# A change to a kernel

A Trainium2 kernel in raw Bass. Each change is traced through the code before it is run; then its result is given, and at the end why.

## The inputs

From the reference program:

~~~python
kernel_name = 'mk_xattn_ffn_d2_seqx_r4_4503e3'
~~~

The reference program's inputs, by name, type and shape:

~~~text
x: float32 [2, 512, 512]
ctx_2048: float32 [2, 1024, 512]
L0_ffn_gate_w: float32 [8, 512]
L0_ffn_w1: float32 [8, 512, 1024]
L0_ffn_w2: float32 [8, 1024, 512]
L0_ffn_w3: float32 [8, 512, 1024]
L1_xattn_Wq: float32 [512, 512]
L1_xattn_bq: float32 [512]
L1_xattn_Wkv: float32 [512, 1024]
L1_xattn_bkv: float32 [1024]
L1_xattn_Wp: float32 [512, 512]
L1_xattn_bp: float32 [512]
L1_ffn_w_gate: float32 [2048, 512]
L1_ffn_w_up: float32 [2048, 512]
L1_ffn_w_down: float32 [512, 2048]
L1_ffn_ln_weight: float32 [2048]
~~~

## The kernel

This version passes the check below. Parts that the changes do not touch are left out, as marked.

~~~python
from contextlib import ExitStack
import concourse.bass as bass
from concourse import mybir
F32 = mybir.dt.float32
BF16 = mybir.dt.bfloat16
F16 = mybir.dt.float16
I16 = mybir.dt.int16
I32 = mybir.dt.int32
U8 = mybir.dt.uint8
ALU = mybir.AluOpType
ACT = mybir.ActivationFunctionType
X = mybir.AxisListType.X
BYTES = {F32: 4, I32: 4, BF16: 2, F16: 2, I16: 2, U8: 1}
P = 128
B, SQ, SK, D = 2, 512, 1024, 512
H, HD = 16, 32
T = B * SQ
NT = T // P
NC = B * SK // P
KC = D // P
E, EH = 8, 1024
EC = EH // P
SLOTS = 2 * T // P + E - 1
FI = 2048
FC = FI // P
UNITS = B * H
QT, KT = SQ // P, SK // P
# ... lines 28 to 35 left out
K2 = 2 * HD
MAGIC = 12582912.0
# ... lines 38 to 42 left out
V_STEPS = 5
# ... lines 44 to 54 stand in the diff
    pairs = max((n - 3) // 2, 0)
    if pairs:
        with eng.Fori(1, pairs + 1) as i:
            body(2 * i, 0, i, False, False)
            body(2 * i + 1, 1, i, False, False)
    for u in range(2 + 2 * pairs, n):
        body(u, u % 2, u // 2, False, u == n - 1)
# ... lines 62 to 69 left out
def program(nc, x, ctx_in, gate_w, w1, w2, w3, Wq, bq, Wkv, bkv, Wp, bp, w_gate, w_up, w_down, ln_w, out, stop=99):
    with ExitStack() as stack:
        def sem(name):
            return stack.enter_context(nc.semaphore(name))
        ARENA = 207 * 1024
        arena = stack.enter_context(nc.sbuf_tensor("arena", [P, ARENA], U8))
        scores = stack.enter_context(nc.psum_tensor("scores", [P, 4 * 512], F32))
        bank4 = stack.enter_context(nc.psum_tensor("bank4", [P, 512], F32))
        bank5 = stack.enter_context(nc.psum_tensor("bank5", [P, 512], F32))
        bank6 = stack.enter_context(nc.psum_tensor("bank6", [P, 512], F32))
        bank7 = stack.enter_context(nc.psum_tensor("bank7", [P, 512], F32))
        class Region:
            def __init__(self, start, end=ARENA):
                self.at, self.end = start, end
            def take(self, dtype, *shape):
                n = BYTES[dtype]
                for s in shape:
                    n *= s
                view = arena[:, self.at:self.at + n].bitcast(dtype)
                self.at += (n + 31) // 32 * 32
                assert self.at <= self.end, "the region is full"
                names = "abcdef"[:len(shape)]
                if len(shape) > 1:
                    sizes = {names[i]: shape[i] for i in range(len(shape))}
                    view = view.rearrange(f"p ({' '.join(names)}) -> p {' '.join(names)}", **sizes)
                return view
# ... lines 96 to 101 stand in the diff
        vint = keep.take(BF16, NC, D)
        svrow = keep.take(F32, D)
        idf = keep.take(F32, P)
        idb = keep.take(BF16, P)
# ... lines 106 to 110 left out
        iota_s = keep.take(F32, SLOTS + 1)
        stats = keep.take(F32, NT, 6)
# ... lines 113 to 119 stand in the diff
        wkv_loaded = sem("wkv_loaded")
        ctx_loaded = [sem(f"ctx_loaded{a}") for a in range(2)]
# ... lines 122 to 129 stand in the diff
        ones_set = sem("ones_set")
        v_step, vmax_ready = sem("v_step"), sem("vmax_ready")
        rk = Region(base)
# ... lines 133 to 139 left out
        kf, kx, kr, kd, kqr = (rk.take(F32, H, HD) for _ in range(5))
        kam, ks, kinv = (rk.take(F32, H) for _ in range(3))
# ... lines 142 to 147 stand in the diff
        kst = [ra.take(BF16, KT, KROW) for _ in range(2)]
        vst = [ra.take(BF16, KT, KROW) for _ in range(2)]
        qst = [ra.take(BF16, QT, QROW) for _ in range(2)]
        kA = [ra.take(BF16, SK) for _ in range(2)]
        kC = [ra.take(BF16, SK) for _ in range(2)]
        qA = [ra.take(BF16, SQ) for _ in range(2)]
        qC = [ra.take(BF16, SQ) for _ in range(2)]
        oatt = ra.take(F32, B, H, QT, HD)
        xn0 = oatt.rearrange("p b h t d -> p (b h t d)").rearrange("p (t d) -> p t d", t=NT)
        qr = Region(ra.at).take(F32, NT, D)
        eP = ra.take(F32, NP)
# ... lines 159 to 166 stand in the diff
        wbuf = [(rm.take(F32, 2, KC, EH), rm.take(F32, EC, D)) for _ in range(2)]
        xsin = [rm.take(F32, D) for _ in range(2)]
        xsT = [rm.take(F32, KC, P) for _ in range(2)]
        sg = rm.take(F32, EH)
# ... lines 171 to 189 stand in the diff
        xn3 = rq.take(F32, NT, D)
        XT3 = rq.take(F32, KC, T)
# ... lines 192 to 207 left out
        pT = [rq.take(BF16, NC, P) for _ in range(2)]
        rsum = [rq.take(F32, NT) for _ in range(2)]
# ... lines 210 to 215 stand in the diff
        xT4 = rf.take(BF16, KC, T)
        wT = [rf.take(BF16, KC, FI) for _ in range(2)]
# ... lines 218 to 232 stand in the diff
        hqr = rg.take(BF16, FI)
        hqT = rg.take(BF16, FC, P)
        def context_parts(u):
# ... lines 236 to 241 stand in the diff
            return col.rearrange("p (n o) -> p n o", o=1).broadcast_to([P] + shape)
# ... lines 243 to 250 left out
        ka_ready, kc_ready, q_ready, m_ready = (sem(n) for n in ("ka_ready", "kc_ready", "q_ready", "m_ready"))
        smax_done, max_done, m_step = sem("smax_done"), sem("max_done"), sem("m_step")
# ... lines 253 to 257 left out
        gw_turned, gwT_ready = sem("gw_turned"), sem("gwT_ready")
# ... lines 259 to 265 stand in the diff
        up_done, silu_done, h_done = sem("up_done"), sem("silu_done"), sem("h_done")
        h_turned, hT0_ready, hT1_ready = sem("h_turned"), sem("hT0_ready"), sem("hT1_ready")
        y_done, y_ready = sem("y_done"), sem("y_ready")
        y_stored = [sem(f"y_stored{a}") for a in range(2)]
# ... lines 270 to 277 left out
        s_done, s_read, bias_ready = sem("s_done"), sem("s_read"), sem("bias_ready")
# ... lines 279 to 286 stand in the diff
            sem(n) for n in ("gu_done", "fsilu_done", "fh_done", "fsq_done", "fy_done"))
# ... lines 288 to 293 left out
        def _(sp):
            def load_ctx(u, a, k, first, last):
                if past(u, 2):
                    sp.wait_ge(ctx_turned, at(u - 2))
# ... lines 298 to 303 stand in the diff
            sp.wait_ge(qrow_ready, 1)
# ... lines 305 to 324 left out
            for s in range(SLOTS):
                sp.dma_start(xs_d[s * P:(s + 1) * P, :], zero).then_inc(xs_zeroed, 16)
            sp.wait_ge(r_step, R_STEPS)
            with sp.register("expert") as expert:
# ... lines 329 to 344 stand in the diff
                    sp.wait_ge(fout_done, at(t))
                    sp.dma_start(out_t[:, t, :], xres[:, t, :]).then_inc(stored, 16)
# ... lines 347 to 352 stand in the diff
            sp.dma_start(bp_row, bp.partition_broadcast(P)).then_inc(wp_loaded, 16)
# ... lines 354 to 362 left out
            if stop < 5:
# ... lines 364 to 366 left out
# ... lines 367 to 379 stand in the diff
            sp.wait_ge(stored, 16 * NT)
        @block.gpsimd
        def _(pool):
# ... lines 383 to 403 left out
            def store_k(u, a, k, first, last):
                pool.wait_ge(kT_ready, 2 * u + 2)
                pool.dma_start(kst_d[:, :, bass.ds(u * P, P)].rearrange("h r n -> r h n"), kTbuf[a][0:K3]).then_inc(kst_stored[a], 16)
# ... lines 407 to 417 stand in the diff
            pool.memset(zero, 0.0).then_inc(zero_made, 1)
            pool.wait_ge(r_step, R_STEPS)
            pool.wait_ge(xs_zeroed, 16 * SLOTS)
# ... lines 421 to 435 stand in the diff
                pool.wait_ge(qT_ready, 2 * u + 2)
                pool.dma_start(qst_d[:, :, bass.ds(u * P, P)].rearrange("h r n -> r h n"), qTbuf[a][0:K3]).then_inc(qst_stored[a], 16)
            sweep(pool, NT, store_q)
            def stage_v(u, a, k, first, last):
# ... lines 440 to 443 left out
                pool.tensor_copy(vhead[a], vint[:, :, bass.ds(u * HD, HD)]).then_inc(v_staged, 1)
# ... lines 445 to 453 stand in the diff
            def turn_k(u, a):
# ... lines 455 to 457 left out
                for g, bank in enumerate((bank4, bank5)):
                    view = bank[:].bitcast(BF16)
# ... lines 460 to 492 left out
            sweep(pe, NC, kv_tile)
# ... lines 494 to 499 stand in the diff
                view = bank6[:].bitcast(BF16)
                for t in range(KT):
                    ins = pe.transpose(view[:, t * P:(t + 1) * P], kst[a][:, t, 0:P], idb)
                ins.then_inc(k0_turned, 1)
            def turn_queries(u, a, k):
                pe.wait_ge(q_staged[a], 16 * (k + 1))
                pe.wait_ge(ka_ready, at(u))
                view = bank6[:].bitcast(BF16)
                for t in range(QT):
                    pe.transpose(view[:, t * P:(t + 1) * P], qst[a][:, t, HD:HD + P], idb)
                for t in range(QT):
                    ins = pe.transpose(view[0:K2, SQ + t * P:SQ + (t + 1) * P], qst[a][:, t, 0:K2], idb)
                ins.then_inc(q_turned, 1)
            def smax(u, b, t):
                s = 1024 * (t % 2)
                if t == 0:
                    pe.wait_ge(q_ready, 2 * u + 1)
                if past(u, 1) or t >= 2:
                    pe.wait_ge(max_done, QT * u + t - 1)
                q = qA[b][:, t * P:(t + 1) * P]
                pe.matmul(scores[:, s:s + 512], q, kA[b][:, 0:512], start=True, stop=True)
                n = (t + 1) * P
# ... lines 522 to 532 stand in the diff
                    pe.wait_ge(kc_ready, at(u))
                    pe.wait_ge(m_ready, at(u))
                if not (first and k < 2):
                    pe.wait_ge(exp_done, KT * u + k - 1)
                else:
                    pe.wait_ge(kT_ready, 2 * NC)
                bank = (bank4, bank5)[k % 2]
# ... lines 540 to 546 stand in the diff
            def pv(u, a, k, r, first):
                if k == 0:
                    pe.wait_ge(v_in[a], 16 * (r + 1))
                    if not first:
                        pe.wait_ge(rl_done, at(u - 1))
                if k % 2 == 0:
                    pe.wait_ge(p2_done, 4 * u + k // 2 + 1)
                    pe.wait_ge(p1_done, 4 * u + k // 2 + 1)
                for t in range(max(0, k - HALF), QT):
                    c = OFF[k] + (t * P - (SQ - WID[k]))
                    for part in (p1, p2):
                        ins = pe.matmul(bank7[:, t * 97:t * 97 + 97], part[:, c:c + P], vst[a][:, k, HD:HD + 97],
                                        start=(k == 0 and t == 0 and part is p1), stop=(k == KT - 1 and t == QT - 1 and part is p2),
                                        skip_group_check=True)
                if k == KT - 1:
# ... lines 562 to 587 stand in the diff
            pe.wait_ge(ones_set, 3)
# ... lines 589 to 594 stand in the diff
            pe.wait_ge(gw_loaded, 16)
            pe.wait_ge(m_ready, UNITS)
            pe.wait_ge(exp_done, UNITS * KT)
# ... lines 598 to 731 left out
            for t in range(NT):
# ... lines 733 to 738 left out
                bank = (bank4, bank5)[t % 2]
# ... lines 740 to 743 left out
            for t in range(NT):
                pe.wait_ge(oT_ready, at(t))
                bank = (bank6, bank7)[t % 2]
                if t >= 2:
                    pe.wait_ge(o_added, 2 * (t - 2) + 1)
                for c in range(KC):
                    ins = pe.matmul(bank[:, :], XT3[:, c, t * P:(t + 1) * P], wp_sb[:, c, :], start=c == 0, stop=c == KC - 1)
# ... lines 751 to 773 stand in the diff
# ... lines 774 to 777 left out
                view = bank[:].bitcast(BF16)
# ... lines 779 to 811 left out
        def _(act):
# ... lines 813 to 849 left out
            def std(n):
                act.wait_ge(ln_var, n)
                act.activation(std0, ln_t[:, 0], ACT.Sqrt).then_inc(ln_std, 1)
            std(1)
            for b in range(B):
                act.wait_ge(ln_step, LN_STEPS - NT + (b + 1) * QT)
                rows = xn0[:, b * QT:(b + 1) * QT].rearrange("p t (h d) -> p t h d", h=H)
# ... lines 857 to 860 left out
                act.activation(parts[:, :, :, 1], qr[:, b * QT:(b + 1) * QT].rearrange("p t (h d) -> p t h d", h=H), ACT.Copy).then_inc(qs2, 1)
            def copy_keys(u, b):
                act.wait_ge(k0_turned, at(u))
# ... lines 864 to 870 stand in the diff
                    for j in (2 * g, 2 * g + 1):
                        if j == 2 * g and not first:
# ... lines 873 to 880 stand in the diff
                    s, e = OFF[2 * g], OFF[2 * g + 1] + WID[2 * g + 1]
# ... lines 882 to 890 stand in the diff
            def copy_rows(dst, turned, ready, banks):
# ... lines 892 to 898 left out
            def slot(u, a, k, first, last):
# ... lines 900 to 905 left out
                act.activation(hT[:, 0:4].rearrange("p c n -> p (c n)"), bank4[:, :], ACT.Copy).then_inc(hT0_ready, 1)
                if past(u, 2):
# ... lines 908 to 913 stand in the diff
                return
            std(3)
# ... lines 916 to 941 left out
            sweep(act, H, a1_head)
# ... lines 943 to 960 stand in the diff
                               ACT.Copy).then_inc(x4T_ready, 1)
# ... lines 962 to 979 left out
        def _(dve):
            def kv_tile(u, a, k, first, last):
# ... lines 982 to 985 left out
                dve.tensor_tensor(by_head(cr), by_head(cin[a]), parts[:, :, 0], ALU.subtract).then_inc(cr_done, 1)
                dve.wait_ge(k_proj, at(u))
                if first:
# ... lines 989 to 1004 stand in the diff
                dve.wait_ge(c2_done, at(u))
                dve.tensor_tensor(parts[:, :, 3], by_head(cr), parts[:, :, 1], ALU.subtract).then_inc(c3_done, 1)
                dve.wait_ge(kq1_done, at(u))
                dve.wait_ge(kd_done, at(u))
                dve.tensor_tensor(kqr, kd, krow[a][:, :, 0], ALU.subtract).then_inc(kqr_done, 1)
# ... lines 1010 to 1016 stand in the diff
# ... lines 1017 to 1019 left out
            dve.reciprocal(vinv, svrow).then_inc(v_step, 1)
            dve.wait_ge(v_step, 3)
# ... lines 1022 to 1027 stand in the diff
                            lambda: dve.tensor_tensor(tmp[:, 2], var, tmp[:, 1], ALU.mult),
                            lambda: dve.tensor_tensor(tmp[:, 3], tmp[:, 2], std, ALU.add),
# ... lines 1030 to 1076 left out
            def copy_keys(u, b):
                dve.wait_ge(ka_ready, at(u))
                dve.tensor_copy(kC[b][0:K2], kA[b][0:K2]).then_inc(kc_ready, 1)
            def copy_q(u, b):
                dve.wait_ge(q_turned, at(u))
                dve.tensor_copy(qA[b], bank6[:].bitcast(BF16)[:, 0:SQ]).then_inc(q_ready, 1)
                dve.tensor_copy(qC[b][0:K2], bank6[:].bitcast(BF16)[0:K2, SQ:2 * SQ]).then_inc(q_ready, 1)
            def take_max(u, t):
                s = 1024 * (t % 2)
                dve.wait_ge(smax_done, QT * u + t + 1)
                dve.reduce_max(mx[:, t:t + 1], scores[:, s:s + 512 + (t + 1) * P], X).then_inc(max_done, 1)
            def split_m(u, first):
                dve.wait_ge(max_done, QT * u + QT)
# ... lines 1090 to 1101 stand in the diff
                dve.tensor_tensor(p2[:, s:e], eP[:, s:e], p1[:, s:e], ALU.subtract).then_inc(p2_done, 1)
            def finish_unit(u, first):
# ... lines 1104 to 1111 left out
                dve.tensor_tensor(oatt.rearrange("p b h t d -> p (b h) t d")[:, bass.ds(u, 1)].rearrange("p u t d -> p (u t) d"),
# ... lines 1113 to 1143 stand in the diff
                dve.tensor_tensor(by_head(xres[:, t]), by_head(xres[:, t]), oatt[:, t // QT, :, t % QT], ALU.add).then_inc(att_added, 1)
# ... lines 1145 to 1203 left out
            def slot(u, a, k, first, last):
# ... lines 1205 to 1213 left out
                dve.tensor_copy(hT[:, 4:8].rearrange("p c n -> p (c n)"), bank5[:, :]).then_inc(hT1_ready, 1)
# ... lines 1215 to 1221 stand in the diff
                    dve.scalar_tensor_tensor(xres[:, t], grow[2 * t + j], r1[8 + j][:, t:t + 1], xres[:, t], ALU.mult, ALU.add).then_inc(moe_added, 1)
# ... lines 1223 to 1293 left out
            if stop < 5:
# ... lines 1295 to 1321 stand in the diff
            def s(ins):
                nonlocal n
                ins.then_inc(f_step, 1)
                n += 1
                dve.wait_ge(f_step, n)
            s(dve.tensor_reduce(am4, xn4, X, ALU.max, apply_absolute_value=True))
            s(dve.tensor_scalar(sx4, am4, 1e-5, None, ALU.max))
            s(dve.reciprocal(sr4, sx4))
# ... lines 1330 to 1336 stand in the diff
            for t in range(NT):
# ... lines 1338 to 1364 left out
            s(dve.tensor_tensor(fsm[:, 7], fsm[:, 1], hm, ALU.mult))
# ... lines 1366 to 1372 stand in the diff
            for t in range(NT):
                dve.tensor_scalar(hball[:, t], hball[:, t], fsm[:, 10, t:t + 1], MAGIC, ALU.mult, ALU.add).then_inc(f2_step, 1)
# ... lines 1375 to 1383 left out
def kernel(**inputs):
# ... lines 1385 to 1389 left out
    for name in _INS:
        a = np.ascontiguousarray(inputs[name])
        arrays[f"in_{name}"] = a
        args.append(nc.dram_tensor(f"in_{name}", a.shape, mybir.dt.from_np(a.dtype), kind="ExternalInput").ap())
    args.append(nc.dram_tensor("out_0", (B, SQ, D), F32, kind="ExternalOutput").ap())
    program(nc, *args)
    return run_bass_kernel_spmd(nc, [arrays], core_ids=[0]).results[0]["out_0"]
~~~

## The check

Each version is built for the chip and then run in the instruction-level simulator with its race detector on. The run must end, and the outputs must be finite and agree with the reference within bounds. A version can fail by a data race, a semaphore race, a deadlock, NaN or inf, wrong values, a read of memory that it has not written, or a refusal by the build. The simulator fills memory that was never written with NaN and refuses most reads of bytes that still belong to an earlier tile. The race detector takes semaphore waits and drains, with what follows from them, as order. Queue order serves between TensorE's matmuls and transposes, except in the row-tile case below; on another engine it does not order a compute instruction's write after an earlier compute instruction's read, whatever the distance. It also counts as data races, when nothing orders them, two engines on one PSUM bank and 32-partition quadrant, reads included; two matmuls from different row tiles of one tiling mode into one bank and quadrant; and two Pool instructions in which different Q7 cores both read or both write the same 16 partitions, the cores being counted from each operand's start partition. A wait on an engine's compute instruction covers its earlier compute instructions. Most reads of SBUF or PSUM bytes last written under another tensor's name are refused, padding included.

## Change 1, to the kernel above

~~~diff
--- before.py
+++ after.py
@@ -44,11 +44,13 @@
 LN_STEPS = 3 * NT + 6
 R_ASSIGNED, R_STEPS = 17, 36
 F_STEPS_Q = 7 + 2 * NT
-FW_GROUPS = 2 * FC + 2 * KC
+FW_GROUPS = 3 * FC * KC // 8
 def at(u):
     return u + 1
 def past(u, n):
     return not isinstance(u, int) or u >= n
+def within(u, n):
+    return not isinstance(u, int) or u < n
 def sweep(eng, n, body):
     for u in range(2):
         body(u, u, 0, u == 0, u == n - 1)
@@ -96,6 +98,7 @@
         kst_d = nc.dram_tensor("kst_d", (H, K3, B * SK), BF16, kind="Internal").ap()
         qst_d = nc.dram_tensor("qst_d", (H, K3, T), BF16, kind="Internal").ap()
         xs_d = nc.dram_tensor("xs_d", (SLOTS * P, D), F32, kind="Internal").ap()
+        tern_d = nc.dram_tensor("tern_d", (3, P, FI * D // P), BF16, kind="Internal").ap()
         ys_d = nc.dram_tensor("ys_d", (SLOTS * P, D), F32, kind="Internal").ap()
         keep = Region(0)
         xres = keep.take(F32, NT, D)
@@ -113,7 +116,8 @@
         mv = keep.take(F32, NT, 2)
         std0 = keep.take(F32, NT)
         ln_t = keep.take(F32, 6, NT)
-        small = keep.take(F32, 64)
+        wsums = keep.take(F32, NC, 3)
+        wst = keep.take(F32, 5, 3)
         base = keep.at
         consts_made = sem("consts_made")
         x_loaded = [sem(f"x_loaded{b}") for b in range(B)]
@@ -122,8 +126,7 @@
         ctx_turned, ctxT_ready = sem("ctx_turned"), sem("ctxT_ready")
         c1_done, cr_done, c2_done, c3_done = (sem(n) for n in ("c1_done", "cr_done", "c2_done", "c3_done"))
         k_proj, v_proj, kf_done, vf_done = (sem(n) for n in ("k_proj", "v_proj", "kf_done", "vf_done"))
-        kam_done, ks_done, kinv_done, kx_done, kr_done, kd_done = (
-            sem(n) for n in ("kam_done", "ks_done", "kinv_done", "kx_done", "kr_done", "kd_done"))
+        k_step, kd_done = sem("k_step"), sem("kd_done")
         kq1_done, kqr_done, kq2_done, krow_ready = (sem(n) for n in ("kq1_done", "kqr_done", "kq2_done", "krow_ready"))
         k_turned, kT_ready = sem("k_turned"), sem("kT_ready")
         kst_stored = [sem(f"kst_stored{a}") for a in range(2)]
@@ -142,6 +145,7 @@
         krow = [rk.take(BF16, H, 3, HD) for _ in range(2)]
         kTbuf = [rk.take(BF16, H, P) for _ in range(2)]
         vf = rk.take(F32, NC, D)
+        wpiece = [rk.take(F32, 3, D) for _ in range(2)]
         vam = kf.rearrange("p a b -> p (a b)")
         ra = Region(after_kvrow)
         qrow = ra.take(BF16, B, H, QT, QROW)
@@ -159,8 +163,7 @@
         p1 = ra.take(F16, NP)
         p2 = ra.take(F16, NP)
         mx = ra.take(F32, QT)
-        mr = ra.take(F32, QT)
-        mparts = ra.take(BF16, QT, 4)
+        mparts = ra.take(BF16, QT, 2)
         osum = ra.take(F32, QT, HD)
         rl = ra.take(F32, QT)
         rm = Region(base)
@@ -171,19 +174,25 @@
         hb = rm.take(F32, EH)
         hT = rm.take(F32, EC, P)
         yb = [rm.take(F32, D) for _ in range(2)]
+        posi = rm.take(I32, 2, NT)
+        slot_e = rm.take(I32, SLOTS + 1)
+        r1 = [rm.take(F32, NT) for _ in range(10)]
+        m_mark = rm.at
         xn = rm.take(F32, NT, D)
         XT = rm.take(F32, KC, T)
         gw = rm.take(F32, D)
         gwT = rm.take(F32, KC, E)
         zero = rm.take(F32, D)
         r8 = [rm.take(F32, NT, E) for _ in range(12)]
-        r1 = [rm.take(F32, NT) for _ in range(10)]
         asg = rm.take(BF16, NT, E)
         te = [rm.take(F32, E) for _ in range(6)]
-        posi = rm.take(I32, 2, NT)
         cmp = rm.take(F32, SLOTS + 1, E)
         slot_f = rm.take(F32, SLOTS + 1)
-        slot_e = rm.take(I32, SLOTS + 1)
+        rw = Region(m_mark)
+        WCOLS = 4 * D
+        wchunk = [rw.take(F32, WCOLS) for _ in range(2)]
+        above, below = (rw.take(BF16, WCOLS) for _ in range(2))
+        tern = [rw.take(BF16, WCOLS) for _ in range(2)]
         gath = Region(base)
         grow = [gath.take(F32, D) for _ in range(2 * NT)]
         rq = Region(base)
@@ -210,6 +219,7 @@
         rrec = rq.take(F32, NT)
         otmp = rq.take(F32, NT, HD)
         oh = rq.take(F32, NT, D)
+        frow = [rq.take(BF16, FC, D) for _ in range(2)]
         rf = Region(base)
         xn4 = rf.take(F32, NT, D)
         xq4 = rf.take(BF16, NT, D)
@@ -218,15 +228,11 @@
         wdT = rf.take(BF16, FC, D)
         lnw = rf.take(F32, FI)
         am4, sx4, sr4 = (rf.take(F32, NT) for _ in range(3))
-        wsum = rf.take(F32, FC)
-        wst = rf.take(F32, 12)
         gscale = rf.take(F32, 2, NT)
         ssq = rf.take(F32, NT)
         fsm = rf.take(F32, 12, NT)
         f_mark = rf.at
-        wld = rf.take(F32, FC, D)
-        wtmp = rf.take(F32, 2, FC // 2, D)
-        wint = rf.take(BF16, FC, D)
+        frow.append(rf.take(BF16, FC, D))
         rg = Region(f_mark)
         hball = rg.take(F32, NT, FI)
         sgb = rg.take(F32, FI)
@@ -236,6 +242,7 @@
             rows = kvrow.rearrange("p b h t c -> p b h (t c)")
             view = rows[:, bass.ds(u // KT, 1), :, bass.ds((u % KT) * KROW, KBLK * HD)]
             return view.rearrange("p b h (c d) -> p (b h) c d", d=HD)
+        w_rows = [w_gate, w_up, w_down.rearrange("o (c n) -> (o c) n", n=D)]
         def by_head(row):
             return row.rearrange("p (h d) -> p h d", h=H)
         def each(col, shape):
@@ -259,7 +266,7 @@
         xn_turned, xT_ready, logits_done = sem("xn_turned"), sem("xT_ready"), sem("logits_done")
         r_step, r_exp, ranks_done = sem("r_step"), sem("r_exp"), sem("ranks_done")
         scattered = sem("scattered")
-        gathered = [sem(f"gathered{t}") for t in range(NT)]
+        gathered = [sem(f"gathered{t}") for t in range(NT // 2)]
         w_loaded = [sem(f"w_loaded{a}") for a in range(2)]
         xs_loaded = [sem(f"xs_loaded{a}") for a in range(2)]
         xs_turned, xsT_ready = sem("xs_turned"), sem("xsT_ready")
@@ -279,8 +286,12 @@
         p_ready, p_turned, pT_lo, pT_hi = (sem(n) for n in ("p_ready", "p_turned", "pT_lo", "pT_hi"))
         av_done, a_post = sem("av_done"), sem("a_post")
         o_turned, oT_ready, o_proj, o_added = (sem(n) for n in ("o_turned", "oT_ready", "o_proj", "o_added"))
-        fw_loaded, lnw_loaded = sem("fw_loaded"), sem("lnw_loaded")
-        fw_step, fw_sum, fw_all, fw_int = (sem(n) for n in ("fw_step", "fw_sum", "fw_all", "fw_int"))
+        wpiece_loaded = [sem(f"wpiece_loaded{a}") for a in range(2)]
+        wpiece_done, wsum_done, wsum_all, w_mean = (sem(n) for n in ("wpiece_done", "wsum_done", "wsum_all", "w_mean"))
+        w_in = [sem(f"w_in{a}") for a in range(2)]
+        w_step, tern_made = sem("w_step"), sem("tern_made")
+        tern_stored = [sem(f"tern_stored{a}") for a in range(2)]
+        frow_loaded, fd_loaded, lnw_loaded = sem("frow_loaded"), sem("fd_loaded"), sem("lnw_loaded")
         fw_turned, fwT_ready = sem("fw_turned"), sem("fwT_ready")
         f_step, x4_turned, x4T_ready = sem("f_step"), sem("x4_turned"), sem("x4T_ready")
         gu_done, fsilu_done, fh_done, fsq_done, fy_done = (
@@ -298,6 +309,10 @@
                     sp.wait_ge(c1_done, at(u - 2))
                     sp.wait_ge(cr_done, at(u - 2))
                 sp.dma_start(cin[a], ctx_t[bass.ds(u, 1)].rearrange("a p d -> p (a d)")).then_inc(ctx_loaded[a], 16)
+                if past(u, 2):
+                    sp.wait_ge(wpiece_done, at(u - 2))
+                for w in range(3):
+                    sp.dma_start(wpiece[a][:, w], w_rows[w][bass.ds(u * P, P), :]).then_inc(wpiece_loaded[a], 16)
             sweep(sp, NC, load_ctx)
             for b in range(B):
                 sp.dma_start(xres[:, b * QT:(b + 1) * QT, :], x_t[:, b * QT:(b + 1) * QT, :]).then_inc(x_loaded[b], 16)
@@ -329,16 +344,14 @@
                 def load_slot(u, a, k, first, last):
                     sp.reg_load(expert, slot_e[0:1, bass.ds(u, 1)])
                     e = sp.snap(expert)
-                    if first:
-                        sp.wait_ge(scattered, 16 * 2 * NT)
-                    if past(u, 2):
-                        sp.wait_ge(xs_turned, at(u - 2))
-                    sp.dma_start(xsin[a], xs_d[bass.ds(u * P, P), :]).then_inc(xs_loaded[a], 16)
                     if past(u, 2):
                         sp.wait_ge(y_done, at(u - 2))
                     sp.dma_start(wbuf[a][0][:, 0], w1[bass.ds(e, 1)].rearrange("e (k p) n -> p (e k) n", p=P)).then_inc(w_loaded[a], 16)
                     sp.dma_start(wbuf[a][0][:, 1], w3[bass.ds(e, 1)].rearrange("e (k p) n -> p (e k) n", p=P)).then_inc(w_loaded[a], 16)
                     sp.dma_start(wbuf[a][1], w2[bass.ds(e, 1)].rearrange("e (k p) n -> p (e k) n", p=P)).then_inc(w_loaded[a], 16)
+                    if first:
+                        sp.wait_ge(scattered, 16 * 2 * NT)
+                    sp.dma_start(xsin[a], xs_d[bass.ds(u * P, P), :]).then_inc(xs_loaded[a], 16)
                 sweep(sp, SLOTS, load_slot)
             if stop < 3:
                 for t in range(NT):
@@ -347,6 +360,10 @@
                 sp.wait_ge(stored, 16 * NT)
                 return
             sp.wait_ge(moe_added, 2 * NT)
+            for a in range(2):
+                sp.wait_ge(tern_stored[a], 16 * 6)
+            for w in range(2):
+                sp.dma_start(frow[w].rearrange("p o n -> p (o n)"), tern_d[w]).then_inc(frow_loaded, 16)
             sp.dma_start(wq_sb, Wq.rearrange("(k p) n -> p k n", p=P)).then_inc(wq_loaded, 16)
             sp.dma_start(bq_row, bq.partition_broadcast(P)).then_inc(wq_loaded, 16)
             sp.dma_start(wp_sb, Wp.rearrange("(k p) n -> p k n", p=P)).then_inc(wp_loaded, 16)
@@ -367,13 +384,8 @@
                 sp.wait_ge(stored, 16 * NT)
                 return
             sp.wait_ge(o_added, 2 * NT)
+            sp.dma_start(frow[2].rearrange("p o n -> p (o n)"), tern_d[2]).then_inc(fd_loaded, 16)
             sp.dma_start(lnw, ln_w.partition_broadcast(P)).then_inc(lnw_loaded, 16)
-            for w, src in enumerate((w_gate, w_up)):
-                if w:
-                    sp.wait_ge(fw_int, 2 * w)
-                sp.dma_start(wld, src.rearrange("(o p) n -> p o n", p=P)).then_inc(fw_loaded, 16)
-            sp.wait_ge(fw_int, 4)
-            sp.dma_start(wld.rearrange("p (o c) n -> p o (c n)", o=KC), w_down.rearrange("(o p) n -> p o n", p=P)).then_inc(fw_loaded, 16)
             for t in range(NT):
                 sp.wait_ge(fout_done, at(t))
                 sp.dma_start(out_t[:, t, :], xres[:, t, :]).then_inc(stored, 16)
@@ -407,11 +419,14 @@
             sweep(pool, NC, store_k)
             pool.wait_ge(v_step, 1)
             pool.partition_all_reduce(svrow, vam, P, bass.bass_isa.ReduceOp.absmax).then_inc(vmax_ready, 1)
+            pool.wait_ge(wsum_done, 1)
+            pool.partition_all_reduce(wst[:, 1], wst[:, 0], P, bass.bass_isa.ReduceOp.add).then_inc(wsum_all, 1)
+            pool.wait_ge(wsum_all, 1)
             pool.wait_ge(v_step, V_STEPS)
             for a in range(2):
                 pool.wait_ge(kst_stored[a], 16 * (NC // 2))
             for a in range(2):
-                pool.memset(kC[a][K2:K2 + 3, :], 1.0).then_inc(ones_set, 1)
+                pool.memset(kC[a][K2:K2 + 2, :], 1.0).then_inc(ones_set, 1)
             if stop < 2:
                 return
             pool.wait_ge(att_added, NT)
@@ -421,15 +436,40 @@
             for t in range(NT):
                 for j in range(2):
                     pool.indirect_dma_start(xs_d, bass.IndirectOffsetOnAxis(ap=posi[:, j, t:t + 1], axis=0), xn[:, t, :], None).then_inc(scattered, 16)
-            def store_y(u, a, k, first, last):
-                pool.wait_ge(y_ready, at(u))
-                pool.dma_start(ys_d[bass.ds(u * P, P), :], yb[a]).then_inc(y_stored[a], 16)
-            sweep(pool, SLOTS, store_y)
+            pool.wait_ge(scattered, 16 * 2 * NT)
+            pool.wait_ge(w_mean, 3)
+            def load_chunk(g):
+                w, c, a = g // 4, g % 4, g % 2
+                if w < 2:
+                    src = w_rows[w].rearrange("(o p) n -> p o n", p=P)[:, 4 * c:4 * c + 4]
+                    pool.dma_start(wchunk[a].rearrange("p (o n) -> p o n", n=D), src).then_inc(w_in[a], 16)
+                else:
+                    pool.dma_start(wchunk[a], w_down[c * P:(c + 1) * P, :]).then_inc(w_in[a], 16)
+            def f(ins):
+                ins.then_inc(w_step, 1)
+            load_chunk(0)
+            for g in range(12):
+                w, c, a = g // 4, g % 4, g % 2
+                if g < 11:
+                    if g:
+                        pool.wait_ge(w_step, 2 * g)
+                    load_chunk(g + 1)
+                if g:
+                    pool.wait_ge(tern_made, g)
+                if g >= 2:
+                    pool.wait_ge(tern_stored[a], 16 * (g // 2))
+                pool.wait_ge(w_in[a], 16 * (g // 2 + 1))
+                f(pool.tensor_scalar(above, wchunk[a], wst[:, 3, w:w + 1], None, ALU.is_gt))
+                f(pool.tensor_scalar(below, wchunk[a], wst[:, 4, w:w + 1], None, ALU.is_lt))
+                pool.wait_ge(w_step, 2 * g + 2)
+                pool.tensor_tensor(tern[a], above, below, ALU.subtract).then_inc(tern_made, 1)
+                pool.wait_ge(tern_made, g + 1)
+                pool.dma_start(tern_d[w][:, c * WCOLS:(c + 1) * WCOLS], tern[a]).then_inc(tern_stored[a], 16)
             for a, m in ((0, (SLOTS + 1) // 2), (1, SLOTS // 2)):
                 pool.wait_ge(y_stored[a], 16 * m)
             for t in range(NT):
                 for j in range(2):
-                    pool.indirect_dma_start(grow[2 * t + j], None, ys_d, bass.IndirectOffsetOnAxis(ap=posi[:, j, t:t + 1], axis=0)).then_inc(gathered[t], 16)
+                    pool.indirect_dma_start(grow[2 * t + j], None, ys_d, bass.IndirectOffsetOnAxis(ap=posi[:, j, t:t + 1], axis=0)).then_inc(gathered[t // 2], 16)
             if stop < 3:
                 return
             def store_q(u, a, k, first, last):
@@ -445,9 +485,6 @@
             sweep(pool, H, stage_v)
             if stop < 5:
                 return
-            for w in range(3):
-                pool.wait_ge(fw_sum, w + 1)
-                pool.partition_all_reduce(wst[:, 3 + w:4 + w], wst[:, w:w + 1], P, bass.bass_isa.ReduceOp.add).then_inc(fw_all, 1)
         @block.tensor
         def _(pe):
             pe.wait_ge(consts_made, CONSTS)
@@ -494,6 +531,7 @@
             def turn_keys(u, a, k):
                 pe.wait_ge(k_staged[a], 16 * (k + 1))
                 if past(u, 1):
+                    pe.wait_ge(q_ready, 2 * u)
                     pe.wait_ge(m_ready, at(u - 1))
                 else:
                     pe.wait_ge(ctxT_ready, at(NC - 1))
@@ -522,11 +560,11 @@
                 pe.matmul(scores[:, s + 512:s + 512 + n], q, kA[b][:, 512:512 + n], start=True, stop=False)
                 pe.matmul(scores[:, s + 512 + n - P:s + 512 + n], idb, mask_q, start=False, stop=True).then_inc(smax_done, 1)
             def turn_m(u, b):
-                pe.wait_ge(m_step, 4 * u + 4)
+                pe.wait_ge(m_step, 2 * u + 2)
                 pe.wait_ge(q_ready, 2 * u + 2)
                 view = bank6[:].bitcast(BF16)
                 for t in range(QT):
-                    ins = pe.transpose(view[K2:K2 + 3, t * P:(t + 1) * P], mparts[:, t, 0:3], idb)
+                    ins = pe.transpose(view[K2:K2 + 2, t * P:(t + 1) * P], mparts[:, t, 0:2], idb)
                 ins.then_inc(m_turned, 1)
             def st(u, a, k, first):
                 if k == 0:
@@ -540,7 +578,7 @@
                 w = WID[k]
                 diag = k >= HALF
                 pe.matmul(bank[:, 0:w], kA[a][:, k * P:(k + 1) * P], qA[a][:, SQ - w:SQ], start=True, stop=False)
-                ins = pe.matmul(bank[:, 0:w], kC[a][0:K2 + 3, k * P:(k + 1) * P], qC[a][0:K2 + 3, SQ - w:SQ], start=False, stop=not diag)
+                ins = pe.matmul(bank[:, 0:w], kC[a][0:K2 + 2, k * P:(k + 1) * P], qC[a][0:K2 + 2, SQ - w:SQ], start=False, stop=not diag)
                 if diag:
                     ins = pe.matmul(bank[:, 0:P], idb, mask_k, start=False, stop=True)
                 ins.then_inc(st_done, 1)
@@ -562,26 +600,27 @@
                     ins.then_inc(pv_done, 1)
             def att_unit(u, a, r, first, last):
                 b = 1 - a
-                st(u, a, 0, first); st(u, a, 1, first)
                 if not last:
-                    turn_keys(u + 1, b, r + a)
+                    smax(u + 1, b, 0); smax(u + 1, b, 1)
                 st(u, a, 2, first); st(u, a, 3, first)
                 if not last:
-                    turn_queries(u + 1, b, r + a)
+                    smax(u + 1, b, 2)
                 st(u, a, 4, first); st(u, a, 5, first)
+                pv(u, a, 0, r, first); pv(u, a, 1, r, first)
                 if not last:
-                    smax(u + 1, b, 0); smax(u + 1, b, 1)
-                pv(u, a, 0, r, first); pv(u, a, 1, r, first)
+                    smax(u + 1, b, 3)
                 st(u, a, 6, first); st(u, a, 7, first)
-                if not last:
-                    smax(u + 1, b, 2)
                 pv(u, a, 2, r, first); pv(u, a, 3, r, first)
                 if not last:
-                    smax(u + 1, b, 3)
-                pv(u, a, 4, r, first); pv(u, a, 5, r, first)
+                    turn_m(u + 1, b)
+                if within(u + 2, UNITS):
+                    turn_keys(u + 2, a, r + 1)
                 if not last:
-                    turn_m(u + 1, b)
-                pv(u, a, 6, r, first); pv(u, a, 7, r, first)
+                    st(u + 1, b, 0, False); st(u + 1, b, 1, False)
+                for k in range(4, KT):
+                    pv(u, a, k, r, first)
+                if within(u + 2, UNITS):
+                    turn_queries(u + 2, a, r + 1)
             turn_keys(0, 0, 0)
             turn_queries(0, 0, 0)
             pe.wait_ge(vf_done, NC)
@@ -589,6 +628,9 @@
             for t in range(QT):
                 smax(0, 0, t)
             turn_m(0, 0)
+            turn_keys(1, 1, 0)
+            turn_queries(1, 1, 0)
+            st(0, 0, 0, True); st(0, 0, 1, True)
             sweep(pe, UNITS, att_unit)
             if stop < 2:
                 return
@@ -751,23 +793,19 @@
                 ins.then_inc(o_proj, 1)
             if stop < 5:
                 return
-            g = 0
-            for w in range(3):
-                pe.wait_ge(fw_int, 2 * w + 2)
-                rows = wint if w < 2 else wint.rearrange("p (o c) n -> p o (c n)", o=KC)
-                for o in range(FC if w < 2 else KC):
-                    cols = KC if w < 2 else FC
-                    for c0 in range(0, cols, 8 if w == 2 else 4):
-                        bank = (bank4, bank5)[g % 2]
-                        if g >= 2:
-                            pe.wait_ge(fwT_ready, g - 1)
-                        else:
-                            pe.wait_ge(oT_ready, NT)
-                        view = bank[:].bitcast(BF16)
-                        for c in range(8 if w == 2 else 4):
-                            ins = pe.transpose(view[:, c * P:(c + 1) * P], rows[:, o, (c0 + c) * P:(c0 + c + 1) * P], idb)
-                        ins.then_inc(fw_turned, 1)
-                        g += 1
+            pe.wait_ge(frow_loaded, 32)
+            for g in range(FW_GROUPS):
+                w, o = g // 8, g % 8
+                if g == 16:
+                    pe.wait_ge(fd_loaded, 16)
+                if g >= 2:
+                    pe.wait_ge(fwT_ready, g - 1)
+                else:
+                    pe.wait_ge(oT_ready, NT)
+                view = (bank4, bank5)[g % 2][:].bitcast(BF16)
+                for c in range(8):
+                    ins = pe.transpose(view[:, c * P:(c + 1) * P], frow[w][:, 2 * o + c // 4, (c % 4) * P:(c % 4 + 1) * P], idb)
+                ins.then_inc(fw_turned, 1)
             for t in range(NT):
                 pe.wait_ge(f_step, F_STEPS_Q)
                 bank = (bank6, bank7)[t % 2]
@@ -864,7 +902,7 @@
                 act.activation(kA[b], bank6[:].bitcast(BF16), ACT.Copy).then_inc(ka_ready, 1)
             def copy_m(u, b):
                 act.wait_ge(m_turned, at(u))
-                act.activation(qC[b][K2:K2 + 3, :], bank6[:].bitcast(BF16)[K2:K2 + 3, 0:SQ], ACT.Copy).then_inc(m_ready, 1)
+                act.activation(qC[b][K2:K2 + 2, :], bank6[:].bitcast(BF16)[K2:K2 + 2, 0:SQ], ACT.Copy).then_inc(m_ready, 1)
             def att_unit(u, a, k, first, last):
                 b = 1 - a
                 for g in range(4):
@@ -873,8 +911,6 @@
                             act.wait_ge(p2_done, 4 * (u - 1) + g + 1)
                         act.wait_ge(st_done, KT * u + j + 1)
                         act.activation(eP[:, OFF[j]:OFF[j] + WID[j]], (bank4, bank5)[j % 2][:, 0:WID[j]], ACT.Exp, scale=SCALE).then_inc(exp_done, 1)
-                    if g == 0 and not last:
-                        copy_keys(u + 1, b)
                     if g == 0 and not first:
                         act.wait_ge(pv_done, at(u - 1))
                     act.wait_ge(exp_done, KT * u + 2 * g + 2)
@@ -882,9 +918,12 @@
                     act.activation(p1[:, s:e], eP[:, s:e], ACT.Copy).then_inc(p1_done, 1)
                 if not last:
                     copy_m(u + 1, b)
+                if within(u + 2, UNITS):
+                    copy_keys(u + 2, a)
             act.preload_act_table(ACT.Exp)
             copy_keys(0, 0)
             copy_m(0, 0)
+            copy_keys(1, 1)
             sweep(act, UNITS, att_unit)
             if stop < 2:
                 return
@@ -908,6 +947,8 @@
                     act.wait_ge(y_stored[a], 16 * k)
                 act.wait_ge(y_done, at(u))
                 act.activation(yb[a], bank7[:, :], ACT.Copy).then_inc(y_ready, 1)
+                act.wait_ge(y_ready, at(u))
+                act.dma_start(ys_d[bass.ds(u * P, P), :], yb[a]).then_inc(y_stored[a], 16)
             act.preload_act_table(ACT.Silu)
             sweep(act, SLOTS, slot)
             if stop < 3:
@@ -943,18 +984,18 @@
             copy_rows(XT3, o_turned, oT_ready, (bank4, bank5))
             if stop < 5:
                 return
-            g = 0
-            for w in range(3):
-                for o in range(FC if w < 2 else KC):
-                    for c0 in range(1 if w < 2 else 2):
-                        act.wait_ge(fw_turned, at(g))
-                        bank = (bank4, bank5)[g % 2][:].bitcast(BF16)
-                        if w < 2:
-                            act.activation(wT[w][:, :, o * P:(o + 1) * P], bank[:, 0:KC * P].rearrange("p (c n) -> p c n", c=KC), ACT.Copy).then_inc(fwT_ready, 1)
-                        else:
-                            act.activation(wdT[:, 8 * c0:8 * c0 + 8, o * P:(o + 1) * P], bank.rearrange("p (c n) -> p c n", c=8), ACT.Copy).then_inc(fwT_ready, 1)
-                        g += 1
-            std(4)
+            for g in range(FW_GROUPS):
+                if g == 4:
+                    std(4)
+                w, o = g // 8, g % 8
+                act.wait_ge(fw_turned, at(g))
+                bank = (bank4, bank5)[g % 2][:].bitcast(BF16)
+                if w < 2:
+                    dst = wT[w][:, :, 2 * o * P:2 * (o + 1) * P].rearrange("p c (o n) -> p o c n", o=2)
+                    act.activation(dst, bank.rearrange("p (o c n) -> p o c n", o=2, c=KC), ACT.Copy).then_inc(fwT_ready, 1)
+                else:
+                    dst = wdT[:, 8 * (o % 2):8 * (o % 2) + 8, (o // 2) * P:(o // 2 + 1) * P]
+                    act.activation(dst, bank.rearrange("p (c n) -> p c n", c=8), ACT.Copy).then_inc(fwT_ready, 1)
             for t in range(NT):
                 act.wait_ge(x4_turned, at(t))
                 act.activation(xT4[:, :, t * P:(t + 1) * P], (bank6, bank7)[t % 2][:].bitcast(BF16)[:, 0:KC * P].rearrange("p (c n) -> p c n", c=KC),
@@ -989,16 +1030,16 @@
                     dve.wait_ge(wkv_loaded, 32)
                 dve.tensor_tensor(kf.rearrange("p h d -> p (h d)"), scores[:, 0:D], bkv_row[:, 0:D], ALU.add).then_inc(kf_done, 1)
                 dve.wait_ge(kf_done, at(u))
-                dve.tensor_reduce(kam, kf, X, ALU.max, apply_absolute_value=True).then_inc(kam_done, 1)
-                dve.wait_ge(kam_done, at(u))
-                dve.tensor_scalar(ks, kam, 1.0 / 127.0, 1e-8, ALU.mult, ALU.max).then_inc(ks_done, 1)
-                dve.wait_ge(ks_done, at(u))
-                dve.reciprocal(kinv, ks).then_inc(kinv_done, 1)
-                dve.wait_ge(kinv_done, at(u))
-                dve.tensor_tensor(kx, kf, each(kinv, [H, HD]), ALU.mult).then_inc(kx_done, 1)
-                dve.wait_ge(kx_done, at(u))
-                dve.tensor_scalar(kr, kx, MAGIC, MAGIC, ALU.add, ALU.subtract).then_inc(kr_done, 1)
-                dve.wait_ge(kr_done, at(u))
+                dve.tensor_reduce(kam, kf, X, ALU.max, apply_absolute_value=True).then_inc(k_step, 1)
+                dve.wait_ge(k_step, 5 * u + 1)
+                dve.tensor_scalar(ks, kam, 1.0 / 127.0, 1e-8, ALU.mult, ALU.max).then_inc(k_step, 1)
+                dve.wait_ge(k_step, 5 * u + 2)
+                dve.reciprocal(kinv, ks).then_inc(k_step, 1)
+                dve.wait_ge(k_step, 5 * u + 3)
+                dve.tensor_tensor(kx, kf, each(kinv, [H, HD]), ALU.mult).then_inc(k_step, 1)
+                dve.wait_ge(k_step, 5 * u + 4)
+                dve.tensor_scalar(kr, kx, MAGIC, MAGIC, ALU.add, ALU.subtract).then_inc(k_step, 1)
+                dve.wait_ge(k_step, 5 * u + 5)
                 dve.tensor_tensor(kd, kr, each(ks, [H, HD]), ALU.mult).then_inc(kd_done, 1)
                 dve.wait_ge(v_proj, at(u))
                 dve.tensor_tensor(vf[:, bass.ds(u, 1)].rearrange("p u d -> p (u d)"), scores[:, D:2 * D], bkv_row[:, D:2 * D], ALU.add).then_inc(vf_done, 1)
@@ -1010,7 +1051,12 @@
                 dve.wait_ge(kq2_done, at(u))
                 dve.wait_ge(kqr_done, at(u))
                 dve.tensor_tensor(krow[a][:, :, 2], kqr, krow[a][:, :, 1], ALU.subtract).then_inc(krow_ready, 1)
+                dve.wait_ge(wpiece_loaded[a], 48 * (k + 1))
+                dve.tensor_reduce(wsums[:, bass.ds(u, 1)].rearrange("p u w -> p (u w)"), wpiece[a], X, ALU.add,
+                                  apply_absolute_value=True).then_inc(wpiece_done, 1)
             sweep(dve, NC, kv_tile)
+            dve.wait_ge(wpiece_done, NC)
+            dve.tensor_reduce(wst[:, 0], wsums.rearrange("p u w -> p w u"), X, ALU.add).then_inc(wsum_done, 1)
             dve.wait_ge(vf_done, NC)
             dve.tensor_reduce(vam, vf.rearrange("p t d -> p d t"), X, ALU.max, apply_absolute_value=True).then_inc(v_step, 1)
             dve.wait_ge(vmax_ready, 1)
@@ -1022,6 +1068,11 @@
             dve.tensor_tensor(vf, vf, vinv.rearrange("p (o d) -> p o d", o=1).broadcast_to([P, NC, D]), ALU.mult).then_inc(v_step, 1)
             dve.wait_ge(v_step, 4)
             dve.tensor_scalar(vint, vf, MAGIC, MAGIC, ALU.add, ALU.subtract).then_inc(v_step, 1)
+            dve.wait_ge(wsum_all, 1)
+            dve.tensor_scalar(wst[:, 2], wst[:, 1], 1.0 / (FI * D), 1e-5, ALU.mult, ALU.max).then_inc(w_mean, 1)
+            dve.wait_ge(w_mean, 1)
+            for j, half in ((3, 0.5), (4, -0.5)):
+                dve.tensor_scalar(wst[:, j], wst[:, 2], half, None, ALU.mult).then_inc(w_mean, 1)
             def rsqrt(var, std, tmp, ready, step, n):
                 dve.wait_ge(ready[0], ready[1])
                 for ins in (lambda: dve.reciprocal(tmp[:, 1], std),
@@ -1090,12 +1141,8 @@
                 if not first:
                     dve.wait_ge(m_turned, at(u - 1))
                 dve.tensor_scalar(mparts[:, :, 0], mx, -1.0, None, ALU.mult).then_inc(m_step, 1)
-                dve.wait_ge(m_step, 4 * u + 1)
-                dve.scalar_tensor_tensor(mr, mx, -1.0, mparts[:, :, 0], ALU.mult, ALU.subtract).then_inc(m_step, 1)
-                dve.wait_ge(m_step, 4 * u + 2)
-                dve.tensor_copy(mparts[:, :, 1], mr).then_inc(m_step, 1)
-                dve.wait_ge(m_step, 4 * u + 3)
-                dve.tensor_tensor(mparts[:, :, 2], mr, mparts[:, :, 1], ALU.subtract).then_inc(m_step, 1)
+                dve.wait_ge(m_step, 2 * u + 1)
+                dve.scalar_tensor_tensor(mparts[:, :, 1], mx, -1.0, mparts[:, :, 0], ALU.mult, ALU.subtract).then_inc(m_step, 1)
             def rest_of_p(u, g):
                 s, e = OFF[2 * g], OFF[2 * g + 1] + WID[2 * g + 1]
                 dve.wait_ge(p1_done, 4 * u + g + 1)
@@ -1113,31 +1160,32 @@
                                   osum, each(rl, [QT, HD]), ALU.mult).then_inc(o_done, 1)
             def att_unit(u, a, k, first, last):
                 b = 1 - a
-                if not last:
-                    copy_keys(u + 1, b)
                 if not first:
                     finish_unit(u - 1, not past(u, 2))
+                if not last:
+                    take_max(u + 1, 0)
+                    take_max(u + 1, 1)
                 rest_of_p(u, 0)
                 if not last:
-                    copy_q(u + 1, b)
+                    take_max(u + 1, 2)
                 rest_of_p(u, 1)
-                if not last:
-                    take_max(u + 1, 0)
-                rest_of_p(u, 2)
-                if not last:
-                    take_max(u + 1, 1)
-                    take_max(u + 1, 2)
-                rest_of_p(u, 3)
                 if not last:
                     take_max(u + 1, 3)
                     split_m(u + 1, False)
-                else:
+                rest_of_p(u, 2)
+                rest_of_p(u, 3)
+                if within(u + 2, UNITS):
+                    copy_keys(u + 2, a)
+                    copy_q(u + 2, a)
+                if last:
                     finish_unit(u, False)
             copy_keys(0, 0)
             copy_q(0, 0)
             for t in range(QT):
                 take_max(0, t)
             split_m(0, True)
+            copy_keys(1, 1)
+            copy_q(1, 1)
             sweep(dve, UNITS, att_unit)
             dve.wait_ge(o_done, UNITS)
             for t in range(NT):
@@ -1215,7 +1263,7 @@
             copy_slot(0, 0)
             sweep(dve, SLOTS, slot)
             for t in range(NT):
-                dve.wait_ge(gathered[t], 32)
+                dve.wait_ge(gathered[t // 2], 64)
                 for j in range(2):
                     if j:
                         dve.wait_ge(moe_added, 2 * t + 1)
@@ -1295,27 +1343,6 @@
                 for t in range(NT):
                     dve.tensor_copy(xres[:, t], xres[:, t]).then_inc(fout_done, 1)
                 return
-            n = 0
-            def f(ins):
-                nonlocal n
-                ins.then_inc(fw_step, 1)
-                n += 1
-                dve.wait_ge(fw_step, n)
-            for w in range(3):
-                dve.wait_ge(fw_loaded, 16 * (w + 1))
-                f(dve.tensor_reduce(wsum, wld, X, ALU.add, apply_absolute_value=True))
-                dve.tensor_reduce(wst[:, w:w + 1], wsum, X, ALU.add).then_inc(fw_sum, 1)
-                dve.wait_ge(fw_all, w + 1)
-                f(dve.tensor_scalar(wst[:, 6 + w:7 + w], wst[:, 3 + w:4 + w], 1.0 / (FI * D), 1e-5, ALU.mult, ALU.max))
-                f(dve.reciprocal(wst[:, 9 + w:10 + w], wst[:, 6 + w:7 + w]))
-                for j in range(2):
-                    half = wld[:, j * FC // 2:(j + 1) * FC // 2]
-                    f(dve.tensor_scalar(wtmp[:, 0], half, wst[:, 9 + w:10 + w], 0.5, ALU.mult, ALU.is_gt))
-                    f(dve.tensor_scalar(wtmp[:, 1], half, wst[:, 9 + w:10 + w], -0.5, ALU.mult, ALU.is_lt))
-                    if w and j == 0:
-                        dve.wait_ge(fw_turned, FC * w)
-                    dve.tensor_tensor(wint[:, j * FC // 2:(j + 1) * FC // 2], wtmp[:, 0], wtmp[:, 1], ALU.subtract).then_inc(fw_int, 1)
-                    dve.wait_ge(fw_int, 2 * w + j + 1)
             layer_norm(3, xn4)
             dve.wait_ge(ln_step, 4 * LN_STEPS)
             n = 0
@@ -1330,7 +1357,7 @@
             s(dve.tensor_scalar(am4, sr4, 127.0, None, ALU.mult))
             s(dve.tensor_scalar(sr4, sx4, 1.0 / 127.0, None, ALU.mult))
             for w in range(2):
-                s(dve.tensor_scalar(gscale[:, w], sr4, wst[:, 6 + w:7 + w], None, ALU.mult))
+                s(dve.tensor_scalar(gscale[:, w], sr4, wst[:, 2, w:w + 1], None, ALU.mult))
             for t in range(NT):
                 dve.tensor_scalar(xn4[:, t], xn4[:, t], am4[:, t:t + 1], MAGIC, ALU.mult, ALU.add).then_inc(f_step, 1)
             n += NT
@@ -1366,7 +1393,7 @@
             s(dve.tensor_scalar(fsm[:, 8], fsm[:, 7], 1e-5, None, ALU.max))
             s(dve.reciprocal(fsm[:, 9], fsm[:, 8]))
             s(dve.scalar_tensor_tensor(fsm[:, 10], fsm[:, 9], 127.0, fsm[:, 1], ALU.mult, ALU.mult))
-            s(dve.tensor_scalar(fsm[:, 11], fsm[:, 8], 1.0 / 127.0, wst[:, 8:9], ALU.mult, ALU.mult))
+            s(dve.tensor_scalar(fsm[:, 11], fsm[:, 8], 1.0 / 127.0, wst[:, 2, 2:3], ALU.mult, ALU.mult))
             def add_down(t):
                 dve.wait_ge(fdown_done, at(t))
                 dve.scalar_tensor_tensor(xres[:, t], (bank6, bank7)[t % 2][:, :], fsm[:, 11, t:t + 1], xres[:, t], ALU.mult, ALU.add).then_inc(fout_done, 1)
~~~

### Trace

1. The diff in order.
- Constants: `FW_GROUPS` becomes 3·16·4/8 = 24, and `within` is added.
- DRAM `tern_d` (3, 128, 8192) is added. `small` (256 B) gives way to `wsums` (192 B) and `wst` (60 B, padded to 64).
- Five K semaphores merge into `k_step`. `wpiece` (2 × 6 KiB) joins `rk`. `mr` goes, and `mparts` shrinks to two parts.
- In `rm`, `posi`, `slot_e` and `r1` move before `m_mark`, and `rw` overlays from there.
- `frow[0..1]` go in `rq` and `frow[2]` at `f_mark`. `gathered` has 4 entries, and the weight semaphores are new.
- SP loads `wpiece`, reorders `load_slot` and loads `frow`. Pool reduces `wst` and makes `tern`. ACT takes over the y store.
- The attention units on PE, ACT and DVE are re-pipelined. FFN weight turning is regrouped, and `std(4)` sits at g == 4.

2. Weight pieces. Each u issues three DMAs on `wpiece_loaded[a]`. DVE waits `48 * (k + 1)`: 48 at u=0, 96 at u=2, 384 at u=14. Could u+2's DMAs fill u's count? SP first waits `wpiece_done, at(u - 2)`, so only one group is in flight per semaphore. Row starts run to 15·128 of 2048, in bounds for all three views. The [P,3,512] input reduces to [P,3].

3. Weight mean. `wpiece_done, NC` precedes the reduction of `wsums`. Pool waits `wsum_done` and DVE waits `wsum_all`. `w_mean` then rises to 1, is waited on, and rises to 3. Pool waits 3, so `wst[:, 3]` and `wst[:, 4]` exist before they are read. Comparing w with ±0.5·mean replaces w/mean against ±0.5. Only last-bit threshold cases can change, far too few to matter.

4. `k_step` rises by five per tile, with waits 5u+1..5u+5, all by DVE itself. At u=15 the last wait is 80, which equals the total.

5. Room in `rw`: 16384 + 8192 + 8192 = 32768 B, exactly `xn` (16384) plus `XT` (16384). It stops short of `gw`. Are those bytes still read? Pool waits `scattered, 16 * 2 * NT`, the last reads of `xn`, and `R_STEPS`, which follows the logits read from `XT`. `r1`, `posi` and `slot_e` lie outside.

6. Ternary loop.
- g=0: chunks 0 and 1 load, `w_in[0]` is 16, `w_step` goes to 2, `tern_made` to 1.
- g=1: waits `w_step` 2 before reloading `wchunk[0]`, and `tern_made` 1 before rewriting `above`.
- g=2: waits `tern_stored[0]` 16.
- g=11: waits `w_step` 22 at the reload point only for g<11, so nothing reloads; `w_in[1]` reaches 96.
Every read-before-rewrite has a wait, and the operands are SBUF, as Pool needs. Six stores per parity match SP's `16 * 6`, so `tern_d` has landed before `frow` is loaded.

7. Slots. The weight loads precede the `scattered` wait. `wbuf` is disjoint from `xn` and `zero`, and its attention-era users precede `R_STEPS`. For `xsin[a]` the `xs_turned` wait went; `y_done, at(u - 2)` is a later PE increment and covers it. ACT waits its own `y_ready` before the DMA and `y_stored[a]` before reusing `yb`. Gathers wait for both full store counts. `gathered[t // 2]` collects four DMAs, and 64 is their full sum.

8. Attention, bank6. `turn_keys(1)` waits `q_ready` 2 and `m_ready` 1. For u+2 it waits 2u+4 and u+2, meaning `copy_q(u+1)` and `copy_m(u+1)` have read the bank. `turn_queries` waits `ka_ready`; `turn_m` waits both q copies. No reader overlaps a PE write.

9. Can the units wait in a ring? At u=0, smax(1,0) needs `max_done` 3, already reached. Middle u: smax 2 needs take_max 0 of u+1, and DVE reaches it after `pv_done` of u−1. `rest_of_p(u,0)` follows take_max 1, whose smax is already issued, so pv 0 proceeds. smax 3 needs take_max 1. `turn_m` needs `m_step` 2u+4, reached after take_max 3. `st(u+1, 0)` needs `exp_done` 8(u+1)−1 and `m_ready`. ACT reaches `copy_m(u+1)` after its four groups, which need st(u,7), issued earlier. No ring appears. The loop body's largest u is 29, so u+2 = 31; units 30 and 31 are Python values and `within` stops them.

10. Buffer reuse. `kA[a]` and `qC[a]` are rewritten for u+2 after turns issued behind st(u,7). `mx` is rewritten on DVE after split_m read it: `copy_keys` waits `ka_ready`, behind turn_keys, behind turn_m, which waited that `m_step`. `eP` waits `p2_done`, which implies `p1_done`. `p1` and `p2` follow `pv_done` of u−1.
The order of the k, q and v loads on SP is left out; turn_keys(u+2) before the last pv relies on K not queueing behind V.

11. Two max parts instead of three: the residual goes straight to bf16. The shift is common to all keys of a query, so softmax division cancels its rounding. Partitions 64:66 are written by memset and `copy_m`, and `K2 + 2` reads just those.

12. FFN turning. For gate and up, group o holds row chunks 2o and 2o+1; bank order (o, c, n) matches the destination view. For down, o=2r+h covers columns 1024h..1024h+1023 of row chunk r, matching `8 * (o % 2)` and `o // 2`. There are 24 increments. Each bank has 1024 bf16 = 2 KiB. Banks wait `fwT_ready, g - 1`, and g<2 waits `oT_ready, NT`.

13. Does ACT overwrite `wT` while projection inputs are live? PE's `fw_turned` follows all projection matmuls, so `wp_sb` is finished. DVE may still add `bp_row` for the last tiles. Groups 0..3 write only `wT[0]`, at base+32..48 KiB; `std(4)` holds later groups for DVE's layer norm, behind its additions. Where `bp_row` and `frow[0..1]` lie in `rq` is left out. Likewise `frow[2]` and `lnw` load while `frow[0..1]` are read, and their disjointness rests on unseen offsets. No overlap can be shown.

14. Semaphores: 13 removed, 14 added, net one. The total is not printed, nor can the full sum of `rk` or `rq` be formed.

15. Weighing: no printed line gives a fault. The riskiest new access is the early `st(u+1)` and bank6 turning, closed by `pe.wait_ge(q_ready, 2 * u)` together with the `m_ready` and `exp_done` waits. The residual risk is region overlap of `frow` or lack of space. The forecast is that the version will pass.

Verdict before the run: it passes the check (chance of passing: 70 in 100).

### Result

The version passed the check.

## Why change 1 passed

A near version failed with a data race:

~~~text
RaceCondition: Serialization hazard (Pool instruction with Q7 core 4 writing SBUF partitions 64-79 then Pool instruction with Q7 core 0 writing SBUF partitions 64-79): the earlier instruction is Pool instruction #38 and engine Pool is only synchronized with Pool instructions through #37 when the current instruction issues; two Q7 cores both reading, or both writing, the same 16 SBUF partitions at the same time can corrupt data and hang the Pool engine (seen on trn2 hardware). Make the Pool engine wait for the earlier instruction's completion before it issues the current one.
Earlier instruction:
[cut]
~~~

From that version to this one:

~~~diff
--- before.py
+++ after.py
@@ -422,4 +422,5 @@
             pool.wait_ge(wsum_done, 1)
             pool.partition_all_reduce(wst[:, 1], wst[:, 0], P, bass.bass_isa.ReduceOp.add).then_inc(wsum_all, 1)
+            pool.wait_ge(wsum_all, 1)
             pool.wait_ge(v_step, V_STEPS)
             for a in range(2):
~~~

The tightest place is Pool's queue around the new second `partition_all_reduce`. It writes `wst[:, 1]` on all 128 partitions, so Q7 core 4 writes partitions 64-79. The next Pool compute instruction is `pool.memset(kC[a][K2:K2 + 2, :], 1.0)`. It starts at partition K2 = 64, and cores are counted from the operand's start, so core 0 writes 64-79.

The near version lacks only `pool.wait_ge(wsum_all, 1)` before that memset. Its message names core 4 then core 0 writing 64-79, with Pool synchronized only through #37; #38 is likely the second reduce.

The neighbouring waits do not cover it. DVE waits `wsum_all` only after its last `v_step` increment, so `V_STEPS` does not imply it, and `kst_stored` counts earlier stores. The first reduce was protected already: DVE waits `vmax_ready` before its later `v_step` increments.

The rule on cores comes from the message. The Trainium skill's GPSIMD engine page agrees that consecutive Pool instructions are no barrier between cores. The message reports the hazard as seen on trn2 hardware; this kernel on a chip is not run.

The trace in hindsight. The forecast was right, but no step decided the real risk. Step 3 covers the new reduction's data path, "DVE waits `wsum_all`", and omits Pool's own wait on it and the memset that follows.

Step 6 is false in "waits `w_step` 22 at the reload point": that wait is `2 * g`, at most 20 at g=10. The 22 is the wait before g=10's subtract.

Step 14 is false in "13 removed, 14 added": 14 go (five K, five `fw_`, four `gathered`) and 15 come. Net one stands.

Steps 10, 13 and 14 leaned on left-out lines. The pass settles, for the simulator, the doubts over `frow` placement, space, semaphore total and a V load queued before K.

To carry over. When a Pool instruction is added, map each operand's partitions to Q7 cores from its own start partition, and check that a wait or an explicit drain covers it before a following Pool instruction whose operand starts elsewhere, where different cores both read, or both write, the same 16 partitions, even when the two share no bytes.
